# A change to a kernel

A Trainium2 kernel in raw Bass. Each change is traced through the code before it is run; then its result is given, and at the end why.

## The inputs

From the reference program:

~~~python
kernel_name = 'mk_adaln_d1_jaxref_r4_f8030c'
_drawn_inputs = setup_inputs
def setup_inputs(seed: int=0):
    np.random.seed(seed)
    _w = jnp.asarray
    def _L0_attn_setup():
        import jax, jax.numpy as jnp
        import numpy as np
        BATCH, SEQ, D_MODEL, D_STATE = (4, 1024, 512, 256)
        key = jax.random.key(seed)
        kx, kb, kc = jax.random.split(key, 3)
        x = jax.random.normal(kx, (BATCH, SEQ, D_MODEL), dtype=jnp.float32)
        B = jax.random.normal(kb, (D_STATE, D_MODEL), dtype=jnp.float32) * 0.01
        C = jax.random.normal(kc, (D_MODEL, D_STATE), dtype=jnp.float32) * 0.01
        D = jnp.zeros((D_MODEL,), dtype=jnp.float32)
        return {'x': x, 'B': B, 'C': C, 'D': D}
    _L0_attn_in = _L0_attn_setup()
    def _L0_ffn_setup():
        import jax, jax.numpy as jnp
        import numpy as np
        E = 8
        K = 2
        DIM = 512
        INTER = 352
        N_SHARED = 2
        STD = 0.02
        key = jax.random.key(seed)
        ks = jax.random.split(key, 9)
        B, S = (2, 512)
        return {'x': jax.random.normal(ks[0], (B, S, DIM), dtype=jnp.float32), 'gate_w': jax.random.normal(ks[1], (E, DIM), dtype=jnp.float32) * STD, 'router_bias': jnp.zeros((E,), dtype=jnp.float32), 'W1': jax.random.normal(ks[2], (E, DIM, INTER), dtype=jnp.float32) * STD, 'W3': jax.random.normal(ks[3], (E, DIM, INTER), dtype=jnp.float32) * STD, 'W2': jax.random.normal(ks[4], (E, INTER, DIM), dtype=jnp.float32) * STD, 'sw1': jax.random.normal(ks[5], (N_SHARED * INTER, DIM), dtype=jnp.float32) * STD, 'sw3': jax.random.normal(ks[6], (N_SHARED * INTER, DIM), dtype=jnp.float32) * STD, 'sw2': jax.random.normal(ks[7], (DIM, N_SHARED * INTER), dtype=jnp.float32) * STD}
    _L0_ffn_in = _L0_ffn_setup()
    _L0_c = _w((lambda *s: np.random.randn(*s).astype(np.float32) * 0.05)(1, 512))
    _L0_wmod = _w((lambda *s: np.random.randn(*s).astype(np.float32) * 0.05)(512, 6 * 512) * 512 ** (-0.5))
    _d = {'L0_attn_x': _L0_attn_in['x'], 'L0_attn_B': _L0_attn_in['B'], 'L0_attn_C': _L0_attn_in['C'], 'L0_attn_D': _L0_attn_in['D'], 'L0_ffn_gate_w': _L0_ffn_in['gate_w'], 'L0_ffn_router_bias': _L0_ffn_in['router_bias'], 'L0_ffn_W1': _L0_ffn_in['W1'], 'L0_ffn_W3': _L0_ffn_in['W3'], 'L0_ffn_W2': _L0_ffn_in['W2'], 'L0_ffn_sw1': _L0_ffn_in['sw1'], 'L0_ffn_sw3': _L0_ffn_in['sw3'], 'L0_ffn_sw2': _L0_ffn_in['sw2'], 'L0_c': _L0_c, 'L0_wmod': _L0_wmod}
    _x0 = _d['L0_attn_x']
    _d['L0_attn_x'] = jax.random.normal(jax.random.fold_in(jax.random.key(seed), 1), (1, 2048, 512), dtype=_x0.dtype)
    del _x0
    return _d
def setup_inputs(seed=0):
    import zlib
    import numpy as np
    out = dict(_drawn_inputs(seed))
    spreads = {'L0_attn_D': (0.0, 0.325), 'L0_ffn_router_bias': (0.0, 0.8)}
    factors = {'L0_attn_B': 6.532,
     'L0_attn_C': 6.521,
     'L0_ffn_gate_w': 8.0,
     'L0_ffn_W1': 7.96,
     'L0_ffn_W3': 7.806,
     'L0_ffn_W2': 7.794,
     'L0_ffn_sw1': 3.999,
     'L0_ffn_sw3': 3.911,
     'L0_ffn_sw2': 3.904}
    for name, (base, spread) in spreads.items():
        noise = np.random.default_rng([zlib.crc32(name.encode()), seed]).standard_normal(out[name].shape)
        drawn = base * np.exp(spread * noise) if base else spread * noise
        out[name] = jnp.asarray(drawn.astype(out[name].dtype))
    for name, factor in factors.items():
        out[name] = (out[name] * factor).astype(out[name].dtype)
    return out
~~~

## The kernel

This version passes the check below. Parts that the changes do not touch are left out, as marked.

~~~python
from contextlib import ExitStack
import concourse.bass as bass
from concourse import mybir
F32 = mybir.dt.float32
F32R = mybir.dt.float32r
BF16 = mybir.dt.bfloat16
I32 = mybir.dt.int32
U32 = mybir.dt.uint32
ALU = mybir.AluOpType
ACT = mybir.ActivationFunctionType
AX = mybir.AxisListType
P = 128
T, D, N, F, E = 2048, 512, 256, 352, 8
KD, KN = D // P, N // P
NT = T // P
NP = NT // 2
KF = -(-F // P)
FP = KF * P
UP = 2 * F
WSZ = KD * UP + KF * D
WDN = KD * UP
PIECES = [(0, WDN // 2), (WDN // 2, WDN), (WDN, WSZ)]
NW = len(PIECES)
SMAX = 2 * T // P + E
SMIN = 2 * T // P
R = T + P
KR, KM, KB = 12, 6, 9
UPA = UP + E
SH = KD * E
SHARED_A, SHARED_B = E + 1, E
CB = 2
NB = 2 * CB
EPS = 1e-5
BIG = 3.0e38
_sizes = [("ident", P), ("tri", P), ("ones", P), ("io", 2 * E), ("io8", 2 * E), ("eoff", E),
          ("steps", SMAX), ("thr", NT), ("even", SMAX // 2), ("jseq", E + 2), ("jseq0", E + 2),
          ("par", E + 4)]
COL, _at = {}, 0
for _n, _s in _sizes:
    COL[_n] = (_at, _at + _s)
    _at += _s
CW = _at
TB_ROW, TB_OFF = 0, SMAX
TB_NEED = TB_OFF + SMAX + 1
TB_ORDER = TB_NEED + SMAX + 1
TB_FIN = TB_ORDER + E + 2
TB_ITERS = TB_FIN + E + 2
TB_JEND = TB_ITERS + 1
TB_PAR = TB_ITERS + 2
TBW = TB_PAR + E + 4
def build(nc, x, ccol, wmod, bt, ct, dvec, gwt, rb, w_all, consts, out):
    hs = nc.dram_tensor("hs_rows", (T, D), F32, kind="Internal").ap()
    xs = nc.dram_tensor("xs_rows", (E * R + P, D), F32, kind="Internal").ap()
    ys = nc.dram_tensor("ys_rows", (SMAX * P, D), F32, kind="Internal").ap()
    xth = nc.dram_tensor("xt_high", (T, D), F32, kind="Internal").ap()
    xtl = nc.dram_tensor("xt_low", (T, D), F32, kind="Internal").ap()
    with ExitStack() as ctx:
        def sb(name, shape, dt=F32):
            return ctx.enter_context(nc.sbuf_tensor(name, shape, dt))
        def sem(name):
            return ctx.enter_context(nc.semaphore(name))
        bank = [ctx.enter_context(nc.psum_tensor(f"bank{i}", [P, 512], F32)) for i in range(8)]
        cst = sb("cst", [P, CW])
        def const(name):
            return cst[:, COL[name][0]:COL[name][1]]
# ... lines 66 to 68 left out
        x_all = sb("x_all", [P, NT, D])
        whi = sb("whi", [P, SH + 2 * WSZ], F32R)
        wlo = sb("wlo", [P, SH + 2 * WSZ], F32R)
        raw = sb("raw", [P, WSZ])
        mods = sb("mods", [P, 6, D])
# ... lines 74 to 86 left out
        zrow = sb("zrow", [P, D])
        tbuf = sb("tbuf", [P, 2, D])
        tmpa = sb("tmpa", [P, 2, D])
        h2 = sb("h2", [P, 2, D])
# ... lines 91 to 109 left out
        oh = sb("oh", [P, NT, 2, E])
# ... lines 111 to 116 left out
        mask = sb("mask", [P, 2, E], BF16)
        rbase = sb("rbase", [P, E])
        idx4 = [sb(f"idx4{b}", [P, 4], U32) for b in range(2)]
        idxb = sb("idxb", [P, 2 * NB], U32)
        sw = sb("sw", [P, NT, 2])
        den = sb("den", [P, NT])
        wts = sb("wts", [P, NT, 2])
        pos = sb("pos", [P, NT, 2])
        nE = sb("nE", [P, E])
        idx = [[sb(f"idx{j}{k}", [P, 1], U32) for k in range(2)] for j in range(2)]
# ... lines 127 to 129 left out
        tl = sb("tl", [P, E])
        cum = sb("cum", [P, E])
        base = sb("base", [P, E])
# ... lines 133 to 138 left out
        xah, xal = sb("xah", [P, 2, D], F32R), sb("xal", [P, 2, D], F32R)
# ... lines 140 to 144 left out
        gth, gtl = sb("gth", [P, FP], F32R), sb("gtl", [P, FP], F32R)
# ... lines 146 to 148 left out
        ybuf = tmpa
        hrow = [mods[:, 0:2, :], tmpa[:, :, :]]
        rowb = [raw[:, 2 * t * D:2 * t * D + 2 * D].rearrange("p (k d) -> p k d", k=2) for t in range(NB)]
        btr = xtf[:, :, :].rearrange("p b d -> p (b d)").rearrange("p (k n) -> p k n", k=KD)
        cga = h2
        dbc = a12[:, 1, :]
        silb = [gbuf[:, k * P:(k + 1) * P] for k in range(KF)] + [big3[:, 0:P]]
# ... lines 156 to 201 left out
        s_xts = sem("s_xts")
# ... lines 203 to 212 left out
        w_hi, w_raw, w_ready = [sem(f"w_hi{k}") for k in range(NW)], sem("w_raw"), sem("w_ready")
        q = {}
        for sec in "ASC":
            for n in ("xt", "xhi", "xlo", "up", "silu", "g", "gt", "ghi", "glo", "dn", "y", "idx"):
                q[sec, n] = sem(f"{n}_{sec}")
            q[sec, "xin"] = [sem(f"xin{j}_{sec}") for j in range(2)]
            q[sec, "ydma"] = [sem(f"ydma{j}_{sec}") for j in range(2)]
        s_gath = [sem(f"s_gath{j}") for j in range(2)]
        s_c2, s_c3, s_c4 = sem("s_c2"), sem("s_c3"), sem("s_c4")
        s_by, s_bx, s_bidx = sem("s_by"), sem("s_bx"), sem("s_bidx")
        s_brow = [sem(f"s_brow{t}") for t in range(NB)]
        s_b1, s_b2, s_b3, s_b4, s_bout = (sem(n) for n in ("s_b1", "s_b2", "s_b3", "s_b4", "s_bout"))
        block = ctx.enter_context(nc.Block())
        WM = [1, 0, 2, 4, 3, 5]
        SLOT, LOADED, MBANK = [0, 1, 2, 0, 1, 0], [16, 16, 16, 32, 32, 48], [0, 1, 0, 1, 7, 7]
# ... lines 228 to 248 left out
        def pairs_of_b(eng):
            return eng.value_load(ti[0:1, TB_ITERS:TB_ITERS + 1], min_val=NP - 2, max_val=SMAX // 2 - 2) + 2
# ... lines 251 to 262 left out
        def steps(eng, step, known, unrolled=False):
            for i in range(CB):
                for j in range(2):
                    step(i, j, None, "B")
            iters = known()
            for i in range(CB, CB + 2):
                for j in range(2):
                    step(i, j, None, "S")
            with eng.Fori(CB + 2, iters + (CB - 1)) as i:
                for j in range(2):
                    step(i, j, None, "S")
            for j in range(2):
                step(iters + (CB - 1), j, -1, "S")
            first = NP - 1 if unrolled else CB + 2
            for c in range(CB, first):
                for j in range(2):
                    step(iters + c, j, c, "C")
            if not unrolled:
                with eng.Fori(first, NP - 1) as c:
                    for j in range(2):
                        step(iters + c, j, c, "C")
            for j in range(2):
                step(iters + (NP - 1), j, NP - 1, "C")
            return iters
        @block.sync
        def _(sp):
# ... lines 289 to 341 left out
            def body(it, lo, hi):
                if lo == NP + 2:
                    sp.wait_ge(s_stp, NP)
                    sp.wait_ge(s_xts, 32 * (NP - 1))
                    for t in range(2):
                        load_x(t, t)
                    sp.wait_ge(s_nat, NP * 16)
                    sp.wait_ge(s_xd, NP)
                    rows_of_pair(NP - 2, 1)
                    sp.wait_ge(s_scat, 64 * (NP - 2))
                    rows_of_pair(NP - 1, 0)
                elif routes(lo, hi):
                    p = it - 4
                    left = value(sp, p * 64)
                    sp.wait_ge(s_nat, p * 16 + 16)
                    if lo > 4:
                        sp.wait_ge(s_scat, left)
                    rows_of_pair(p, 0)
                if live(3, lo, hi):
                    store_x(it - 3)
                if live(2, lo, hi):
                    p = it - 2
                    sp.wait_ge(s_h2, p * 2 + 2)
                    sp.dma_start(hs[bass.ds(p * 2 * P, 2 * P), :].rearrange("(b p) d -> p b d", p=P),
                                 h2[:, :, :]).then_inc(s_nat, 16)
# ... lines 367 to 382 left out
            def store_out(c, j):
                sp.wait_ge(s_c4, (c - CB) * 2 + (j + 1))
                sp.dma_start(out[bass.ds(c * (2 * P) + j * P, P), :], ybuf[:, j, :]).then_inc(q["C", "ydma"][j], 16)
            def store_first(t):
                sp.wait_ge(s_b4, t + 1)
                sp.dma_start(out[t * P:(t + 1) * P, :], rowb[t][:, 1, :]).then_inc(s_bout, 16)
# ... lines 389 to 425 left out
                    m = (c - CB) * 2 + j - 4
                    if 0 <= m < 2 * NB and m % 2 == 1:
                        store_first(m // 2)
            for c in (NP - 2, NP - 1):
                for j in range(2):
                    store_out(c, j)
            for j in range(2):
                sp.wait_ge(q["C", "ydma"][j], 16 * (NP - CB))
            sp.wait_ge(s_bout, 16 * NB)
        @block.gpsimd
        def _(pool):
            pool.memset(eps_t[:, :], EPS).then_inc(pchain, 1)
            pool.memset(mhalf[:, :], -0.5).then_inc(pchain, 1)
            pool.memset(zrow[:, :], 0.0).then_inc(pchain, 1)
            pool.memset(mone[:, :], -1.0).then_inc(s_mone, 1)
            pool.wait_ge(pchain, 3)
# ... lines 442 to 604 left out
            def gather(c, j):
                m = (c - CB) * 2 + j
                known, used = value(pool, m * 2 + 2), value(pool, m - 1)
                pool.wait_ge(s_tab, 1)
                pool.wait_ge(q["C", "idx"], known)
                if not (isinstance(c, int) and c == CB):
                    pool.wait_ge(s_c2, used)
                for k, dst in ((0, tbuf), (1, xtf)):
                    pool.indirect_dma_start(dst[:, j, :], None, ys[:, :],
                                            bass.IndirectOffsetOnAxis(ap=idx[j][k][:, :], axis=0)
                                            ).then_inc(s_gath[j], 16)
            def gather_first(t, k):
                pool.wait_ge(s_bidx, 1)
                pool.indirect_dma_start(rowb[t][:, k, :], None, ys[:, :],
                                        bass.IndirectOffsetOnAxis(ap=idxb[:, 2 * t + k:2 * t + k + 1], axis=0)
                                        ).then_inc(s_brow[t], 16)
            for j in range(2):
                gather(CB, j)
            for c in range(CB + 1, NP):
                for j in range(2):
                    gather(c, j)
                    n = (c - CB - 1) * 2 + j
                    if n == 0:
                        gather_first(0, 0)
                    if n + 1 < 2 * NB:
                        gather_first((n + 1) // 2, (n + 1) % 2)
        @block.scalar
        def _(act):
            def high(i, j, src):
                act.wait_ge(q["S", "xt"], (i - CB) * 2 + (j + 1))
                act.activation(xbh[:, j, :], src[:, :], ACT.Copy).then_inc(q["S", "xhi"], 1)
            def high_a(p, lo):
                act.wait_ge(s_h2T, p + 1)
                if lo > 3:
                    act.wait_ge(q["A", "up"], p * 2)
                    act.wait_ge(s_xts, p * 32)
                for j in range(2):
# ... lines 642 to 697 left out
            def body(it, lo, hi):
                if live(1, lo, hi) and lo != 3:
                    turned(it - 1, lo)
                if live(3, lo, hi):
                    p = it - 3
                    if lo < NP + 2:
                        high_a(p, lo)
                    if lo == 3:
                        turned(it - 1, lo)
                    if lo > NP:
                        scores(p - 1)
                    if lo == 3:
                        first_weights(2)
                    hidden(p, 0, lo)
                if live(1, lo, hi):
                    states(it - 1, lo)
                if live(0, lo, hi):
                    normalise(it)
                if live(3, lo, hi):
                    hidden(it - 3, 1, lo)
                    if lo < NP:
                        scores(it - 3)
# ... lines 720 to 749 left out
            def result(i, j):
                act.wait_ge(q["S", "dn"], i * 2 + (j + 1))
                if isinstance(i, int) and i == CB:
                    act.wait_ge(s_scat, 64 * (NP - 1))
                    act.wait_ge(s_scat2, 64)
                else:
                    act.wait_ge(q["S", "ydma"][j], (i - CB) * 16)
                act.activation(ybuf[:, j, :], bank[5 + j][:, :], ACT.Copy).then_inc(q["S", "y"], 1)
            def step(i, j, c, sec):
                first, last = sec == "B" and i + j == 0, sec == "C" and isinstance(c, int) and c * 2 + j == NT - 1
                if routed_next(i, j, c, sec):
                    act.wait_ge(q["S", "up"], i * 2 + j)
                    high(i + j, 1 - j, bank[j])
                act.wait_ge(q["S", "up"], i * 2 + (j + 1))
                if first:
                    act.wait_ge(q["A", "g"], NT)
                else:
                    act.wait_ge(q["S", "g"], i * 2 + j)
                act.activation(s1[:, :], bank[2][:, 0:F], ACT.Silu).then_inc(q["S", "silu"], 1)
                act.wait_ge(q["S", "gt"], i * 2 + (j + 1))
                if first:
                    act.wait_ge(q["A", "dn"], NT)
                else:
                    act.wait_ge(q["S", "dn"], i * 2 + j)
                act.activation(gth[:, :], bank[4][:, 0:FP], ACT.Copy).then_inc(q["S", "ghi"], 1)
                if (sec == "S" and not (isinstance(i, int) and i + j == CB)) or (sec == "C" and isinstance(c, int) and c + j == CB):
                    result(i - 1 + j, 1 - j)
            def known():
                act.wait_ge(s_tab, 1)
                return pairs_of_b(act)
            steps(act, step, known)
        @block.tensor
        def _(pe):
            def product(dst, pairs):
                n = len(pairs)
                for m, (ah, al, bh, bl) in enumerate(pairs):
# ... lines 786 to 801 left out
            def state_bias():
                pe.wait_ge(s_cols, 2)
                pe.wait_ge(l_bt, 16)
                for n in range(KN):
                    for k in range(KD):
                        mm = pe.matmul(bank[5][:, n:n + 1], btr[:, k, n * P:(n + 1) * P],
                                       cols[:, 0, k:k + 1], start=(k == 0), stop=(k == KD - 1))
                mm.then_inc(s_bsaT, 1)
            def transposes(dst, src):
                for k in range(KD):
                    mm = pe.transpose(dst[:, k * P:(k + 1) * P], src[:, k * P:(k + 1) * P], ident)
                return mm
            def up(sec, i, j, off, there=None, loaded=None):
                xh, xl = (xah, xal) if sec == "A" else (xbh, xbl)
                if loaded is not None:
                    pe.wait_ge(q["C", "xin"][j], loaded * 32)
                elif sec == "A":
                    pe.wait_ge(q["A", "xlo"], i * 2 + (j + 1))
                else:
                    pe.wait_ge(q["S", "xlo"], (i - CB) * 2 + (j + 1))
                for m in range(KD):
                    a = slice(m * P, (m + 1) * P)
                    if there and m % (KD // 2) == 0:
                        pe.wait_ge(w_ready, there[m // (KD // 2)])
                    for h in range(2):
                        if sec == "A":
                            w, n = m * UPA + h * (E + F), F + (1 - h) * E
                        else:
                            w, n = off + (SH + m * UP + h * F), F
                        wh, wl = whi[:, bass.ds(w, n)], wlo[:, bass.ds(w, n)]
                        dst = bank[2 + h][:, 0:n]
                        pe.matmul(dst, xh[:, j, a], wh, start=(m == 0), stop=False)
                        pe.matmul(dst, xh[:, j, a], wl, start=False, stop=False)
                        mm = pe.matmul(dst, xl[:, j, a], wh, start=False, stop=(m == KD - 1))
                mm.then_inc(q[sec, "up"], 1)
            def down(sec, i, j, off, to, there=None):
                pe.wait_ge(q[sec, "glo"], i * 2 + (j + 1))
                if there:
                    pe.wait_ge(w_ready, there)
                for m in range(KF):
                    a = slice(m * P, (m + 1) * P)
                    w = off + (SH + WDN + m * D)
                    wh, wl = whi[:, bass.ds(w, D)], wlo[:, bass.ds(w, D)]
                    dst = bank[to + j][:, :]
                    pe.matmul(dst, gth[:, a], wh, start=(m == 0), stop=False)
                    pe.matmul(dst, gth[:, a], wl, start=False, stop=False)
                    mm = pe.matmul(dst, gtl[:, a], wh, start=False, stop=(m == KF - 1))
                mm.then_inc(q[sec, "dn"], 1)
            def turn_g(dst):
                for m in range(KF):
                    mm = pe.transpose(dst[:, m * P:(m + 1) * P], gbuf[:, m * P:(m + 1) * P], ident)
                return mm
# ... lines 854 to 999 left out
                for k in range(2):
                    pe.reg_mov(need_up[k], need + (k + 1))
                pe.reg_mov(need_dn[j], need + NW)
            def step(i, j, c, sec):
                first, last = sec == "B" and i + j == 0, sec == "C" and isinstance(c, int) and c * 2 + j == NT - 1
                off, before = WSZ, WSZ
                if sec != "B":
                    off = pe.snap(off_b[j], min_val=0, max_val=WSZ)
                    if not (isinstance(i, int) and i + j == CB):
                        before = pe.snap(off_b[1 - j], min_val=0, max_val=WSZ)
                if routed_next(i, j, c, sec):
                    pe.wait_ge(q["A", "y"], NT)
                    if sec == "S" and not (isinstance(i, int) and i + j == CB):
                        pe.wait_ge(q["S", "xlo"], (i - CB) * 2 + j)
                    turn(i + j, 1 - j, bank[j])
                if first:
                    pe.wait_ge(q["A", "g"], NT)
                    pe.wait_ge(s_lg, NT)
                else:
                    pe.wait_ge(q["S", "g"], i * 2 + j)
                up("S", i, j, off, [NW + 1, NW + 2] if sec == "B" else need_up,
                   i + 1 if sec == "B" else c + 1 if sec == "C" else None)
                if first:
                    ranks(NP - 1)
                    last_tile(NP - 1, NP + 3)
                else:
                    if isinstance(i, int):
                        if CB * 2 >= i * 2 + j - 2 > 0:
                            pe.wait_ge(s_by, i * 2 + j - 2)
                        elif i * 2 + j - 2 > 0:
                            pe.wait_ge(q["S", "y"], i * 2 + j - 2 - NB)
                    elif c is None or isinstance(c, int) and (c - CB) * 2 + j <= 2:
                        pe.wait_ge(q["S", "y"], i * 2 + (j - 2 - NB))
                    else:
                        pe.wait_ge(q["C", "y"], c * 2 + (j - 2 - NB))
                    down("S", i - 1 + j, 1 - j, before, 5, 2 * NW if before is WSZ else need_dn[1 - j])
                if sec == "B" and i + j == CB:
                    pe.wait_ge(s_tab, 1)
                    look_up(0, 0)
                elif sec == "S":
                    look_up(i * 2 + (j + 1 - NB), 1 - j)
                elif sec == "C" and isinstance(c, int) and c + j == CB:
                    pe.reg_mov(off_b[1], off_b[0])
                    pe.reg_mov(need_dn[1], need_dn[0])
                if first:
                    pe.wait_ge(q["A", "glo"], NT)
                pe.wait_ge(q["S", "g"], i * 2 + (j + 1))
                turn_g(bank[4]).then_inc(q["S", "gt"], 1)
            iters = steps(pe, step, lambda: pairs_of_b(pe))
            pe.wait_ge(q["C", "y"], NT - 2 - NB)
            down("S", iters + (NP - 1), 1, pe.snap(off_b[1], min_val=0, max_val=WSZ), 5)
        @block.vector
        def _(dve):
            count = [0]
            def link(ins, wait=True):
                count[0] += 1
                ins.then_inc(chain, 1)
                if wait:
                    dve.wait_ge(chain, count[0])
# ... lines 1059 to 1136 left out
            S, J = SMAX, E + 2
# ... lines 1138 to 1153 left out
                link(dve.scalar_tensor_tensor(nE[:, :], rbase[:, :], -float(P), const("eoff"), ALU.add, ALU.subtract))
# ... lines 1155 to 1346 left out
            link(dve.tensor_scalar(rbase[:, :], const("eoff"), float(P), None, ALU.add), False)
# ... lines 1348 to 1385 left out
                body(it, 5, NP - 1)
            for it in range(NP, NP + 3):
                body(it, it, it)
            def routed():
                n = NT * 2
                ty = state[:, 0:n * E].rearrange("p (t k e) -> p t k e", k=2, e=E)
                yp = state[:, n * E:n * E + n].rearrange("p (t k) -> p t k", k=2)
                scores = sc[:, :, :].unsqueeze(2).to_broadcast([P, NT, 2, E])
                bases = base[:, :].unsqueeze(1).unsqueeze(1).to_broadcast([P, NT, 2, E])
                link(dve.tensor_tensor(ty, oh[:, :, :, :], scores, ALU.mult))
                link(dve.tensor_tensor(base[:, :], cum[:, :], tl[:, :], ALU.subtract), False)
                link(dve.tensor_reduce(sw[:, :, :], ty, AX.X, ALU.add))
                link(dve.scalar_tensor_tensor(base[:, :], base[:, :], float(P), const("eoff"),
                                              ALU.mult, ALU.subtract))
                link(dve.tensor_tensor(den[:, :], sw[:, :, 0], sw[:, :, 1], ALU.add), False)
                link(dve.tensor_tensor(base[:, :], base[:, :], lead[:, 0:E], ALU.subtract))
                link(dve.tensor_scalar(den[:, :], den[:, :], 1e-12, None, ALU.max), False)
                link(dve.tensor_tensor(ty, oh[:, :, :, :], bases, ALU.mult))
                link(dve.reciprocal(den[:, :], den[:, :]), False)
                link(dve.tensor_reduce(yp, ty, AX.X, ALU.add))
                link(dve.tensor_tensor(wts[:, :, :], sw[:, :, :],
                                       den[:, :].unsqueeze(2).to_broadcast([P, NT, 2]), ALU.mult), False)
                link(dve.tensor_tensor(pos[:, :, :], pos[:, :, :], yp, ALU.add))
                dve.tensor_copy(idxb[:, :].rearrange("p (t k) -> p t k", k=2),
                                pos[:, 0:NB, :]).then_inc(s_bidx, 1)
            def offsets(c, j):
                if not (isinstance(c, int) and c == CB):
                    dve.wait_ge(s_gath[j], (c - CB) * 32)
                for k in range(2):
                    dve.tensor_copy(idx[j][k][:, :], pos[:, bass.ds(c * 2 + j, 1), k]).then_inc(q["C", "idx"], 1)
            def finish_b(t):
                y = bank[5 + t % 2][:, :]
                dve.wait_ge(q["S", "dn"], t + 1)
                dve.tensor_tensor(y, y, mods[:, 5, :], ALU.mult).then_inc(s_bx, 1)
                dve.wait_ge(s_bx, t + 1)
                dve.tensor_tensor(x_all[:, t, :], y, x_all[:, t, :], ALU.add).then_inc(s_by, 1)
            def finish_first(t, half):
                y0, y1, w = rowb[t][:, 0, :], rowb[t][:, 1, :], [wts[:, t:t + 1, k] for k in range(2)]
                if half == 0:
                    dve.wait_ge(s_brow[t], 32)
                    dve.tensor_scalar(y0, y0, w[0], None, ALU.mult).then_inc(s_b1, 1)
                    dve.wait_ge(s_b1, t + 1)
                    dve.scalar_tensor_tensor(y1, y1, w[1], y0, ALU.mult, ALU.add).then_inc(s_b2, 1)
                else:
                    dve.wait_ge(s_b2, t + 1)
                    dve.tensor_tensor(y1, y1, mods[:, 5, :], ALU.mult).then_inc(s_b3, 1)
                    dve.wait_ge(s_b3, t + 1)
                    dve.tensor_tensor(y1, y1, x_all[:, t, :], ALU.add).then_inc(s_b4, 1)
            def finish(i, c, j, iters):
                dve.wait_ge(q["S", "dn"], i * 2 + (j + 1))
                xt = x_all[:, c * 2 + j, :]
                y, n = ybuf[:, j, :], (c - CB) * 2 + (j + 1)
                dve.wait_ge(s_gath[j], (c - CB) * 32 + 32)
                if c == CB:
                    dve.wait_ge(q["S", "ydma"][j], iters * 16)
                else:
                    dve.wait_ge(q["C", "ydma"][j], (c - CB) * 16)
                w = [wts[:, c * 2 + j:c * 2 + j + 1, k] for k in range(2)]
                dve.scalar_tensor_tensor(y, tbuf[:, j, :], w[0], bank[5 + j][:, :],
                                         ALU.mult, ALU.add).then_inc(q["C", "y"], 1)
                dve.wait_ge(q["C", "y"], n)
                dve.scalar_tensor_tensor(y, xtf[:, j, :], w[1], y, ALU.mult, ALU.add).then_inc(s_c2, 1)
                dve.wait_ge(s_c2, n)
                dve.tensor_tensor(y, y, mods[:, 5, :], ALU.mult).then_inc(s_c3, 1)
                dve.wait_ge(s_c3, n)
                dve.tensor_tensor(y, y, xt, ALU.add).then_inc(s_c4, 1)
            held = []
            def step(i, j, c, sec):
                first, last = sec == "B" and i + j == 0, sec == "C" and c * 2 + j == NT - 1
                if routed_next(i, j, c, sec):
                    dve.wait_ge(q["S", "up"], i * 2 + j)
                    lows(i + j, 1 - j, bank[j])
                if sec == "B" and i * 2 + j == 1:
                    dve.wait_ge(q["A", "y"], NT)
                    table_rows()
                s0 = sec == "S" and isinstance(i, int) and i + j == CB
                if s0:
                    routed()
                dve.wait_ge(q["S", "silu"], i * 2 + (j + 1))
                dve.wait_ge(q["S", "up"], i * 2 + (j + 1))
                if first:
                    dve.wait_ge(q["A", "gt"], NT)
                else:
                    dve.wait_ge(q["S", "gt"], i * 2 + j)
                if first:
                    route(NP - 1, NP + 3, *range(KM + 1, KR))
                dve.tensor_tensor(gbuf[:, 0:F], s1[:, :], bank[3][:, 0:F], ALU.mult).then_inc(q["S", "g"], 1)
                m = (c - CB) * 2 + j - 3 if sec == "C" else -1
                if 0 <= m < 2 * NB:
                    finish_first(m // 2, m % 2)
                if sec == "B" and i * 2 + j == 1:
                    table_rest()
                if first:
                    finish_a(NP - 1, 1, NP + 3)
                dve.wait_ge(q["S", "ghi"], i * 2 + (j + 1))
                if first:
                    dve.wait_ge(q["A", "dn"], NT)
                else:
                    dve.wait_ge(q["S", "dn"], i * 2 + j)
                dve.tensor_tensor(gtl[:, :], bank[4][:, 0:FP], gth[:, :].bitcast(F32),
                                  ALU.subtract).then_inc(q["S", "glo"], 1)
                if sec == "B" and not first or s0:
                    finish_b(i * 2 + j - 1)
                if sec == "S" and isinstance(i, int) and i == CB + 1:
                    offsets(CB, j)
                if sec == "C" and c + j > CB:
                    finish(i - 1 + j, c - 1 + j, 1 - j, held[0])
                    if not last:
                        offsets(c + j, 1 - j)
            def known():
                held.append(pairs_of_b(dve))
                return held[0]
            route(NP - 1, NP + 3, *range(KM + 1))
            iters = steps(dve, step, known, True)
            finish(iters + (NP - 1), NP - 1, 1, iters)
def kernel(L0_attn_x, L0_attn_B, L0_attn_C, L0_attn_D, L0_ffn_gate_w, L0_ffn_router_bias, L0_ffn_W1,
           L0_ffn_W3, L0_ffn_W2, L0_ffn_sw1, L0_ffn_sw3, L0_ffn_sw2, L0_c, L0_wmod):
    import numpy as np
# ... lines 1504 to 1520 left out
    const = np.zeros((P, CW), f)
# ... lines 1522 to 1526 left out
    put("io", np.tile(np.arange(E), 2))
    put("io8", np.tile(np.arange(E) + E, 2))
# ... lines 1529 to 1549 left out
    args = [nc.dram_tensor(k, a.shape, mybir.dt.from_np(a.dtype), kind="ExternalInput").ap()
            for k, a in arrays.items()]
    res = nc.dram_tensor("out", (T, D), F32, kind="ExternalOutput").ap()
# ... lines 1553 to 1556 left out
~~~

## The check

Each version is built for the chip and then run in the instruction-level simulator with its race detector on. The run must end, and the outputs must be finite and agree with the reference within bounds. A version can fail by a data race, a semaphore race, a deadlock, NaN or inf, wrong values, a read of memory that it has not written, or a refusal by the build. The simulator fills memory that was never written with NaN and refuses most reads of bytes that still belong to an earlier tile.

## Change 1, to the kernel above

~~~diff
--- before.py
+++ after.py
@@ -35,6 +35,9 @@
 _sizes = [("ident", P), ("tri", P), ("ones", P), ("io", 2 * E), ("io8", 2 * E), ("eoff", E),
           ("steps", SMAX), ("thr", NT), ("even", SMAX // 2), ("jseq", E + 2), ("jseq0", E + 2),
           ("par", E + 4)]
+NL = 2
+FIRST_LAST = [*range(NB), *range(NT - NL, NT)]
+WEIGH_AT = [3, 4, 6, 7, 9, 10]
 COL, _at = {}, 0
 for _n, _s in _sizes:
     COL[_n] = (_at, _at + _s)
@@ -117,7 +120,7 @@
         mask = sb("mask", [P, 2, E], BF16)
         rbase = sb("rbase", [P, E])
         idx4 = [sb(f"idx4{b}", [P, 4], U32) for b in range(2)]
-        idxb = sb("idxb", [P, 2 * NB], U32)
+        idxb = sb("idxb", [P, 2 * (NB + NL)], U32)
         sw = sb("sw", [P, NT, 2])
         den = sb("den", [P, NT])
         wts = sb("wts", [P, NT, 2])
@@ -149,6 +152,8 @@
         ybuf = tmpa
         hrow = [mods[:, 0:2, :], tmpa[:, :, :]]
         rowb = [raw[:, 2 * t * D:2 * t * D + 2 * D].rearrange("p (k d) -> p k d", k=2) for t in range(NB)]
+        rowb += [h2, mods[:, 0:2, :]]
+        gth_b, gtl_b = xah[:, 0, 0:FP], xah[:, 1, 0:FP]
         btr = xtf[:, :, :].rearrange("p b d -> p (b d)").rearrange("p (k n) -> p k n", k=KD)
         cga = h2
         dbc = a12[:, 1, :]
@@ -213,14 +218,17 @@
         w_hi, w_raw, w_ready = [sem(f"w_hi{k}") for k in range(NW)], sem("w_raw"), sem("w_ready")
         q = {}
         for sec in "ASC":
-            for n in ("xt", "xhi", "xlo", "up", "silu", "g", "gt", "ghi", "glo", "dn", "y", "idx"):
+            for n in (("y", "idx") if sec == "C" else
+                      ("xt", "xhi", "xlo", "up", "silu", "g", "gt", "ghi", "glo", "dn", "y")):
                 q[sec, n] = sem(f"{n}_{sec}")
             q[sec, "xin"] = [sem(f"xin{j}_{sec}") for j in range(2)]
             q[sec, "ydma"] = [sem(f"ydma{j}_{sec}") for j in range(2)]
         s_gath = [sem(f"s_gath{j}") for j in range(2)]
         s_c2, s_c3, s_c4 = sem("s_c2"), sem("s_c3"), sem("s_c4")
         s_by, s_bx, s_bidx = sem("s_by"), sem("s_bx"), sem("s_bidx")
-        s_brow = [sem(f"s_brow{t}") for t in range(NB)]
+        s_brow = [sem(f"s_brow{t}") for t in range(NB + NL)]
+        s_b0, s_lx, s_lout, s_lup, s_ldn = (sem(n) for n in ("s_b0", "s_lx", "s_lout", "s_lup", "s_ldn"))
+        s_ly = [sem(f"s_ly{t}") for t in range(NL)]
         s_b1, s_b2, s_b3, s_b4, s_bout = (sem(n) for n in ("s_b1", "s_b2", "s_b3", "s_b4", "s_bout"))
         block = ctx.enter_context(nc.Block())
         WM = [1, 0, 2, 4, 3, 5]
@@ -426,11 +434,17 @@
                     m = (c - CB) * 2 + j - 4
                     if 0 <= m < 2 * NB and m % 2 == 1:
                         store_first(m // 2)
-            for c in (NP - 2, NP - 1):
-                for j in range(2):
-                    store_out(c, j)
             for j in range(2):
-                sp.wait_ge(q["C", "ydma"][j], 16 * (NP - CB))
+                store_out(NP - 2, j)
+            for t, cuts in enumerate((1, 2)):
+                for h in range(cuts):
+                    w = slice(h * (D // cuts), (h + 1) * (D // cuts))
+                    sp.wait_ge(s_ly[t], h + 1)
+                    sp.dma_start(out[(NT - NL + t) * P:(NT - NL + t + 1) * P, w],
+                                 rowb[NB + t][:, 1, w]).then_inc(s_lout, 16)
+            for j in range(2):
+                sp.wait_ge(q["C", "ydma"][j], 16 * (NP - CB - 1))
+            sp.wait_ge(s_lout, 48)
             sp.wait_ge(s_bout, 16 * NB)
         @block.gpsimd
         def _(pool):
@@ -614,20 +628,21 @@
                                             bass.IndirectOffsetOnAxis(ap=idx[j][k][:, :], axis=0)
                                             ).then_inc(s_gath[j], 16)
             def gather_first(t, k):
-                pool.wait_ge(s_bidx, 1)
+                pool.wait_ge(s_bidx, 2)
+                if t == NB + 1:
+                    pool.wait_ge(s_xts, 32 * NP)
                 pool.indirect_dma_start(rowb[t][:, k, :], None, ys[:, :],
                                         bass.IndirectOffsetOnAxis(ap=idxb[:, 2 * t + k:2 * t + k + 1], axis=0)
                                         ).then_inc(s_brow[t], 16)
             for j in range(2):
                 gather(CB, j)
-            for c in range(CB + 1, NP):
+            for c in range(CB + 1, NP - 1):
                 for j in range(2):
                     gather(c, j)
                     n = (c - CB - 1) * 2 + j
-                    if n == 0:
-                        gather_first(0, 0)
-                    if n + 1 < 2 * NB:
-                        gather_first((n + 1) // 2, (n + 1) % 2)
+                    if n < NB + NL:
+                        for k in range(2):
+                            gather_first(n, k)
         @block.scalar
         def _(act):
             def high(i, j, src):
@@ -755,29 +770,42 @@
                 else:
                     act.wait_ge(q["S", "ydma"][j], (i - CB) * 16)
                 act.activation(ybuf[:, j, :], bank[5 + j][:, :], ACT.Copy).then_inc(q["S", "y"], 1)
+            def weigh(t):
+                act.wait_ge(s_brow[t], 32)
+                act.wait_ge(s_bidx, 2)
+                act.wait_ge(s_xts, 32 * NP)
+                at_ = FIRST_LAST[t]
+                act.activation(rowb[t][:, 0, :], rowb[t][:, 0, :], ACT.Identity, bias=zrow[:, 0:1],
+                               scale=wts[:, at_:at_ + 1, 0]).then_inc(s_b0, 1)
             def step(i, j, c, sec):
                 first, last = sec == "B" and i + j == 0, sec == "C" and isinstance(c, int) and c * 2 + j == NT - 1
                 if routed_next(i, j, c, sec):
                     act.wait_ge(q["S", "up"], i * 2 + j)
                     high(i + j, 1 - j, bank[j])
-                act.wait_ge(q["S", "up"], i * 2 + (j + 1))
+                if last:
+                    act.wait_ge(s_lup, 1)
+                else:
+                    act.wait_ge(q["S", "up"], i * 2 + (j + 1))
                 if first:
                     act.wait_ge(q["A", "g"], NT)
                 else:
                     act.wait_ge(q["S", "g"], i * 2 + j)
                 act.activation(s1[:, :], bank[2][:, 0:F], ACT.Silu).then_inc(q["S", "silu"], 1)
+                k = (c - CB) * 2 + j if sec == "C" else -1
+                if k in WEIGH_AT:
+                    weigh(WEIGH_AT.index(k))
                 act.wait_ge(q["S", "gt"], i * 2 + (j + 1))
                 if first:
                     act.wait_ge(q["A", "dn"], NT)
-                else:
+                elif not last:
                     act.wait_ge(q["S", "dn"], i * 2 + j)
-                act.activation(gth[:, :], bank[4][:, 0:FP], ACT.Copy).then_inc(q["S", "ghi"], 1)
+                act.activation(gth_b if last else gth[:, :], bank[4][:, 0:FP], ACT.Copy).then_inc(q["S", "ghi"], 1)
                 if (sec == "S" and not (isinstance(i, int) and i + j == CB)) or (sec == "C" and isinstance(c, int) and c + j == CB):
                     result(i - 1 + j, 1 - j)
             def known():
                 act.wait_ge(s_tab, 1)
                 return pairs_of_b(act)
-            steps(act, step, known)
+            steps(act, step, known, True)
         @block.tensor
         def _(pe):
             def product(dst, pairs):
@@ -811,7 +839,7 @@
                 for k in range(KD):
                     mm = pe.transpose(dst[:, k * P:(k + 1) * P], src[:, k * P:(k + 1) * P], ident)
                 return mm
-            def up(sec, i, j, off, there=None, loaded=None):
+            def up(sec, i, j, off, there=None, loaded=None, apart=False):
                 xh, xl = (xah, xal) if sec == "A" else (xbh, xbl)
                 if loaded is not None:
                     pe.wait_ge(q["C", "xin"][j], loaded * 32)
@@ -819,11 +847,12 @@
                     pe.wait_ge(q["A", "xlo"], i * 2 + (j + 1))
                 else:
                     pe.wait_ge(q["S", "xlo"], (i - CB) * 2 + (j + 1))
-                for m in range(KD):
+                for m, h in [(m, h) for h in range(2) for m in range(KD)] if apart else [
+                        (m, h) for m in range(KD) for h in range(2)]:
                     a = slice(m * P, (m + 1) * P)
-                    if there and m % (KD // 2) == 0:
+                    if there and m % (KD // 2) == 0 and h == 0:
                         pe.wait_ge(w_ready, there[m // (KD // 2)])
-                    for h in range(2):
+                    if True:
                         if sec == "A":
                             w, n = m * UPA + h * (E + F), F + (1 - h) * E
                         else:
@@ -833,12 +862,28 @@
                         pe.matmul(dst, xh[:, j, a], wh, start=(m == 0), stop=False)
                         pe.matmul(dst, xh[:, j, a], wl, start=False, stop=False)
                         mm = pe.matmul(dst, xl[:, j, a], wh, start=False, stop=(m == KD - 1))
+                    if apart and h == 0 and m == KD - 1:
+                        mm.then_inc(s_lup, 1)
                 mm.then_inc(q[sec, "up"], 1)
-            def down(sec, i, j, off, to, there=None):
+            def down_last(i, off):
+                pe.wait_ge(q["S", "glo"], i * 2 + 2)
+                for h in range(2):
+                    dst = bank[6 + h][:, h * (D // 2):(h + 1) * (D // 2)]
+                    for m in range(KF):
+                        a = slice(m * P, (m + 1) * P)
+                        w = off + (SH + WDN + m * D + h * (D // 2))
+                        wh, wl = whi[:, bass.ds(w, D // 2)], wlo[:, bass.ds(w, D // 2)]
+                        pe.matmul(dst, gth_b[:, a], wh, start=(m == 0), stop=False)
+                        pe.matmul(dst, gth_b[:, a], wl, start=False, stop=False)
+                        mm = pe.matmul(dst, gtl_b[:, a], wh, start=False, stop=(m == KF - 1))
+                    mm.then_inc(s_ldn, 1)
+            def down(sec, i, j, off, to, there=None, between=None):
                 pe.wait_ge(q[sec, "glo"], i * 2 + (j + 1))
                 if there:
                     pe.wait_ge(w_ready, there)
                 for m in range(KF):
+                    if between and m == 1:
+                        between()
                     a = slice(m * P, (m + 1) * P)
                     w = off + (SH + WDN + m * D)
                     wh, wl = whi[:, bass.ds(w, D)], wlo[:, bass.ds(w, D)]
@@ -1000,6 +1045,9 @@
                 for k in range(2):
                     pe.reg_mov(need_up[k], need + (k + 1))
                 pe.reg_mov(need_dn[j], need + NW)
+            def hidden_turned(i, j):
+                pe.wait_ge(q["S", "g"], i * 2 + (j + 1))
+                turn_g(bank[4]).then_inc(q["S", "gt"], 1)
             def step(i, j, c, sec):
                 first, last = sec == "B" and i + j == 0, sec == "C" and isinstance(c, int) and c * 2 + j == NT - 1
                 off, before = WSZ, WSZ
@@ -1018,7 +1066,7 @@
                 else:
                     pe.wait_ge(q["S", "g"], i * 2 + j)
                 up("S", i, j, off, [NW + 1, NW + 2] if sec == "B" else need_up,
-                   i + 1 if sec == "B" else c + 1 if sec == "C" else None)
+                   i + 1 if sec == "B" else c + 1 if sec == "C" else None, last)
                 if first:
                     ranks(NP - 1)
                     last_tile(NP - 1, NP + 3)
@@ -1032,7 +1080,8 @@
                         pe.wait_ge(q["S", "y"], i * 2 + (j - 2 - NB))
                     else:
                         pe.wait_ge(q["C", "y"], c * 2 + (j - 2 - NB))
-                    down("S", i - 1 + j, 1 - j, before, 5, 2 * NW if before is WSZ else need_dn[1 - j])
+                    down("S", i - 1 + j, 1 - j, before, 5, 2 * NW if before is WSZ else need_dn[1 - j],
+                         (lambda: hidden_turned(i, j)) if last else None)
                 if sec == "B" and i + j == CB:
                     pe.wait_ge(s_tab, 1)
                     look_up(0, 0)
@@ -1043,11 +1092,11 @@
                     pe.reg_mov(need_dn[1], need_dn[0])
                 if first:
                     pe.wait_ge(q["A", "glo"], NT)
-                pe.wait_ge(q["S", "g"], i * 2 + (j + 1))
-                turn_g(bank[4]).then_inc(q["S", "gt"], 1)
+                if not last:
+                    hidden_turned(i, j)
             iters = steps(pe, step, lambda: pairs_of_b(pe))
             pe.wait_ge(q["C", "y"], NT - 2 - NB)
-            down("S", iters + (NP - 1), 1, pe.snap(off_b[1], min_val=0, max_val=WSZ), 5)
+            down_last(iters + (NP - 1), pe.snap(off_b[1], min_val=0, max_val=WSZ))
         @block.vector
         def _(dve):
             count = [0]
@@ -1386,17 +1435,19 @@
                 body(it, 5, NP - 1)
             for it in range(NP, NP + 3):
                 body(it, it, it)
-            def routed():
+            def routed(half):
                 n = NT * 2
                 ty = state[:, 0:n * E].rearrange("p (t k e) -> p t k e", k=2, e=E)
                 yp = state[:, n * E:n * E + n].rearrange("p (t k) -> p t k", k=2)
                 scores = sc[:, :, :].unsqueeze(2).to_broadcast([P, NT, 2, E])
                 bases = base[:, :].unsqueeze(1).unsqueeze(1).to_broadcast([P, NT, 2, E])
-                link(dve.tensor_tensor(ty, oh[:, :, :, :], scores, ALU.mult))
-                link(dve.tensor_tensor(base[:, :], cum[:, :], tl[:, :], ALU.subtract), False)
-                link(dve.tensor_reduce(sw[:, :, :], ty, AX.X, ALU.add))
-                link(dve.scalar_tensor_tensor(base[:, :], base[:, :], float(P), const("eoff"),
-                                              ALU.mult, ALU.subtract))
+                if half == 0:
+                    link(dve.tensor_tensor(ty, oh[:, :, :, :], scores, ALU.mult))
+                    link(dve.tensor_tensor(base[:, :], cum[:, :], tl[:, :], ALU.subtract), False)
+                    link(dve.tensor_reduce(sw[:, :, :], ty, AX.X, ALU.add))
+                    link(dve.scalar_tensor_tensor(base[:, :], base[:, :], float(P), const("eoff"),
+                                                  ALU.mult, ALU.subtract))
+                    return
                 link(dve.tensor_tensor(den[:, :], sw[:, :, 0], sw[:, :, 1], ALU.add), False)
                 link(dve.tensor_tensor(base[:, :], base[:, :], lead[:, 0:E], ALU.subtract))
                 link(dve.tensor_scalar(den[:, :], den[:, :], 1e-12, None, ALU.max), False)
@@ -1406,8 +1457,9 @@
                 link(dve.tensor_tensor(wts[:, :, :], sw[:, :, :],
                                        den[:, :].unsqueeze(2).to_broadcast([P, NT, 2]), ALU.mult), False)
                 link(dve.tensor_tensor(pos[:, :, :], pos[:, :, :], yp, ALU.add))
-                dve.tensor_copy(idxb[:, :].rearrange("p (t k) -> p t k", k=2),
-                                pos[:, 0:NB, :]).then_inc(s_bidx, 1)
+                for t, n, a in ((0, NB, 0), (NB, NL, NT - NL)):
+                    dve.tensor_copy(idxb[:, 2 * t:2 * t + 2 * n].rearrange("p (t k) -> p t k", k=2),
+                                    pos[:, a:a + n, :]).then_inc(s_bidx, 1)
             def offsets(c, j):
                 if not (isinstance(c, int) and c == CB):
                     dve.wait_ge(s_gath[j], (c - CB) * 32)
@@ -1419,21 +1471,32 @@
                 dve.tensor_tensor(y, y, mods[:, 5, :], ALU.mult).then_inc(s_bx, 1)
                 dve.wait_ge(s_bx, t + 1)
                 dve.tensor_tensor(x_all[:, t, :], y, x_all[:, t, :], ALU.add).then_inc(s_by, 1)
-            def finish_first(t, half):
-                y0, y1, w = rowb[t][:, 0, :], rowb[t][:, 1, :], [wts[:, t:t + 1, k] for k in range(2)]
-                if half == 0:
-                    dve.wait_ge(s_brow[t], 32)
-                    dve.tensor_scalar(y0, y0, w[0], None, ALU.mult).then_inc(s_b1, 1)
-                    dve.wait_ge(s_b1, t + 1)
-                    dve.scalar_tensor_tensor(y1, y1, w[1], y0, ALU.mult, ALU.add).then_inc(s_b2, 1)
-                else:
+            def combine(t, part):
+                y0, y1, at_ = rowb[t][:, 0, :], rowb[t][:, 1, :], FIRST_LAST[t]
+                if part == 0:
+                    dve.wait_ge(s_b0, t + 1)
+                    dve.scalar_tensor_tensor(y1, y1, wts[:, at_:at_ + 1, 1], y0, ALU.mult, ALU.add).then_inc(s_b2, 1)
+                elif part == 1:
                     dve.wait_ge(s_b2, t + 1)
                     dve.tensor_tensor(y1, y1, mods[:, 5, :], ALU.mult).then_inc(s_b3, 1)
+                else:
                     dve.wait_ge(s_b3, t + 1)
-                    dve.tensor_tensor(y1, y1, x_all[:, t, :], ALU.add).then_inc(s_b4, 1)
+                    dve.tensor_tensor(y1, y1, x_all[:, at_, :], ALU.add).then_inc(s_b4, 1)
+            def finish_last(t, h, cuts):
+                w = slice(h * (D // cuts), (h + 1) * (D // cuts))
+                y, r, n = bank[5 + t + h][:, w], rowb[NB + t][:, 1, w], t + h + 1
+                dve.tensor_tensor(y, y, mods[:, 5, w], ALU.mult).then_inc(s_lx, 1)
+                dve.wait_ge(s_lx, n)
+                dve.wait_ge(s_b4, NB + t + 1)
+                dve.tensor_tensor(r, y, r, ALU.add).then_inc(s_ly[t], 1)
+            def finish_out(c, j):
+                y, n = ybuf[:, j, :], (c - CB) * 2 + (j + 1)
+                dve.wait_ge(s_c2, n)
+                dve.tensor_tensor(y, y, mods[:, 5, :], ALU.mult).then_inc(s_c3, 1)
+                dve.wait_ge(s_c3, n)
+                dve.tensor_tensor(y, y, x_all[:, c * 2 + j, :], ALU.add).then_inc(s_c4, 1)
             def finish(i, c, j, iters):
                 dve.wait_ge(q["S", "dn"], i * 2 + (j + 1))
-                xt = x_all[:, c * 2 + j, :]
                 y, n = ybuf[:, j, :], (c - CB) * 2 + (j + 1)
                 dve.wait_ge(s_gath[j], (c - CB) * 32 + 32)
                 if c == CB:
@@ -1445,10 +1508,8 @@
                                          ALU.mult, ALU.add).then_inc(q["C", "y"], 1)
                 dve.wait_ge(q["C", "y"], n)
                 dve.scalar_tensor_tensor(y, xtf[:, j, :], w[1], y, ALU.mult, ALU.add).then_inc(s_c2, 1)
-                dve.wait_ge(s_c2, n)
-                dve.tensor_tensor(y, y, mods[:, 5, :], ALU.mult).then_inc(s_c3, 1)
-                dve.wait_ge(s_c3, n)
-                dve.tensor_tensor(y, y, xt, ALU.add).then_inc(s_c4, 1)
+                if n > 1:
+                    finish_out(c, j)
             held = []
             def step(i, j, c, sec):
                 first, last = sec == "B" and i + j == 0, sec == "C" and c * 2 + j == NT - 1
@@ -1459,8 +1520,9 @@
                     dve.wait_ge(q["A", "y"], NT)
                     table_rows()
                 s0 = sec == "S" and isinstance(i, int) and i + j == CB
-                if s0:
-                    routed()
+                b3 = sec == "B" and i * 2 + j == NB - 1
+                if b3:
+                    routed(0)
                 dve.wait_ge(q["S", "silu"], i * 2 + (j + 1))
                 dve.wait_ge(q["S", "up"], i * 2 + (j + 1))
                 if first:
@@ -1470,9 +1532,14 @@
                 if first:
                     route(NP - 1, NP + 3, *range(KM + 1, KR))
                 dve.tensor_tensor(gbuf[:, 0:F], s1[:, :], bank[3][:, 0:F], ALU.mult).then_inc(q["S", "g"], 1)
-                m = (c - CB) * 2 + j - 3 if sec == "C" else -1
-                if 0 <= m < 2 * NB:
-                    finish_first(m // 2, m % 2)
+                if b3:
+                    routed(1)
+                m = (c - CB) * 2 + j - 3 if sec == "C" else -2
+                if m == -1:
+                    finish_out(CB, 0)
+                if m >= 0:
+                    for n in range(2 * m, 2 * m + 2):
+                        combine(n // 3, n % 3)
                 if sec == "B" and i * 2 + j == 1:
                     table_rest()
                 if first:
@@ -1480,24 +1547,30 @@
                 dve.wait_ge(q["S", "ghi"], i * 2 + (j + 1))
                 if first:
                     dve.wait_ge(q["A", "dn"], NT)
-                else:
+                elif not last:
                     dve.wait_ge(q["S", "dn"], i * 2 + j)
-                dve.tensor_tensor(gtl[:, :], bank[4][:, 0:FP], gth[:, :].bitcast(F32),
+                dve.tensor_tensor(gtl_b if last else gtl[:, :], bank[4][:, 0:FP],
+                                  (gth_b if last else gth[:, :]).bitcast(F32),
                                   ALU.subtract).then_inc(q["S", "glo"], 1)
                 if sec == "B" and not first or s0:
                     finish_b(i * 2 + j - 1)
                 if sec == "S" and isinstance(i, int) and i == CB + 1:
                     offsets(CB, j)
-                if sec == "C" and c + j > CB:
+                if last:
+                    dve.wait_ge(q["S", "dn"], i * 2 + j)
+                    finish_last(0, 0, 1)
+                elif sec == "C" and c + j > CB:
                     finish(i - 1 + j, c - 1 + j, 1 - j, held[0])
-                    if not last:
+                    if c + j < NP - 1:
                         offsets(c + j, 1 - j)
             def known():
                 held.append(pairs_of_b(dve))
                 return held[0]
             route(NP - 1, NP + 3, *range(KM + 1))
             iters = steps(dve, step, known, True)
-            finish(iters + (NP - 1), NP - 1, 1, iters)
+            for h in range(2):
+                dve.wait_ge(s_ldn, h + 1)
+                finish_last(1, h, 2)
 def kernel(L0_attn_x, L0_attn_B, L0_attn_C, L0_attn_D, L0_ffn_gate_w, L0_ffn_router_bias, L0_ffn_W1,
            L0_ffn_W3, L0_ffn_W2, L0_ffn_sw1, L0_ffn_sw3, L0_ffn_sw2, L0_c, L0_wmod):
     import numpy as np
~~~

### Trace

1. The diff in order.
- Constants: `NL = 2`, `FIRST_LAST = [0,1,2,3,14,15]`, `WEIGH_AT = [3,4,6,7,9,10]`.
- `idxb` grows from 8 to 12 columns. `rowb` gains `h2` and `mods[:, 0:2, :]`. `gth_b`/`gtl_b` lie in `xah`.
- Semaphores: section C keeps only `y`, `idx`, `xin`, `ydma`. New are two `s_brow`, `s_b0`, `s_lx`, `s_lout`, `s_lup`, `s_ldn`, and two `s_ly`.
- Sync: tiles 14 and 15 are stored from `rowb[4]`, `rowb[5]`.
- Pool: ring gathers end at c=6; `gather_first` covers six tiles.
- Scalar: `weigh`, an unrolled C section, and a changed last step.
- Tensor: `apart`, `down_last` in banks 6 and 7, and `between`.
- Vector: `routed` is split and moved to B step 3; `combine`, `finish_last` and `finish_out` are new.

2. Semaphore budget. Section C drops ten names (12 to 2). The additions are 2+5+2 = 9, so the total falls by one. Every printed use of a C name is `xin`, `ydma`, `y` or `idx`; `up`, `down`, silu and g use `q["S", ...]`. The total cannot exceed the old one. `idxb` grows by 16 bytes per partition.

3. `routed` at B step 3. `table_rest()` ran at B step 1, two DVE steps before. Half 0 produces `sw` and the scaled `base`; both waited links cover the unwaited one, because `chain` counts every link. Half 1 rewrites `ty` after the `sw` reduction, which half 0 waited for. The `wts` write is an unwaited link followed by the waited `pos` link, whose count includes it. The two `idxb` copies then bring `s_bidx` to 2, and both readers wait for 2. The copies fill columns 0:8 from `pos[:, 0:4]` and 8:12 from `pos[:, 14:16]`; t=4 reads columns 8 and 9. Uses of `state` in left-out lines are not visible.

4. C indices, k=(c-2)*2+j, 0..11. `combine` at k≥3 takes n=2(k-3), 2(k-3)+1.
- k=3: (0,0),(0,1). k=4: (0,2),(1,0). k=6: (2,0),(2,1). k=7: (2,2),(3,0). k=9: (4,0),(4,1). k=10: (4,2),(5,0). k=11: (5,1),(5,2).
- Part 0 therefore falls at k=3,4,6,7,9,10, exactly `WEIGH_AT`. `s_b0` reaches t+1 in the same order.

5. Can these waits form a cycle? At n=t Pool first runs `gather` with m=t+2, needing idx 2t+6 and `s_c2` t+1. DVE finishes tile number t+1 at k=t+1, where `offsets` for m=t+2 also runs. For t=5 that is k=6, while ACT weighs t=5 at k=10. For t=0 it is k=1 against k=3. DVE issues g before `combine`, and ACT issues silu before `weigh`. No cycle.

6. Ring counts. `finish` runs at k=1..10, tiles 4..13. `offsets` stops at c+j=6, matching gathers up to c=6. For n=1 `finish_out` is deferred to k=2 (`m == -1`) and precedes `finish(…, CB, 1)`, so `s_c3` and `s_c4` rise in tile order. Stores c=2..6 give 80 on each `ydma`, and the final wait is 16*(8-2-1)=80. The sync loop's earlier stores are partly left out; the printed tail keeps only NP-2.

7. Raw rows are filled sooner: tile 2 (columns 2048..3071) at n=2, tile 3 at n=3. Could raw still hold weights? The first such gather follows `s_c2`≥1. That stands behind the dn of C step 0, whose `down` waited on `need_dn`, all three pieces. 4*1024=4096 fits 4352 columns. Closed.

8. `h2` and `mods[:, 0:2]` as targets. Sync waits `s_nat` for all pairs before the last rows are read back. ACT's first `result` waits `s_scat` 448 and `s_scat2` 64, all eight pairs, and `s_c2` follows it through dn and store ordering. The `mods` gather also waits `s_xts` 256. `store_x` runs to pair 7, so 256 is reached. The product uses `mods[:, 5, :]`, untouched.

9. `weigh` operands: bias `zrow[:, 0:1]` and scale `wts[:, at_:at_ + 1, 0]` are [128,1] fp32 in SBUF; the Trainium skill allows pointer scale and bias on ScalarE. `zrow` is memset by Pool, which waits `pchain` 3 before the gathers that `s_brow` reports, so ACT is ordered after it. Its reuse in left-out lines is not visible.

10. Last `up`. With `apart`, h=0 runs m=0..3 in bank 2 and increments `s_lup`, then h=1 fills bank 3. The `there` waits fire at h=0 only, m=0 and 2, before any use. ACT reads bank 2 while PE writes bank 3. Different banks may be used together by the skill's PSUM page. DVE waits silu and full `up` before reading bank 3. ACT sees `last` because C is now unrolled; PE's final c is the integer NP-1.

11. `between` at m=1. PE has three matmuls in bank 5, then waits g 2i+2. Does DVE need that dn first? Its g needs silu, up and the previous gt only; its preceding `finish` is for tile 13, whose down was in PE step 10. Transposes go to bank 4, whose previous readers passed at the glo wait heading `down`. Bank 5's group stays open, and the transposes clear bits in bank 4 only.

12. ACT and DVE skip the dn wait on the last tile, while PE still reads `gth`/`gtl`. The writes go to `xah[:, 0, 0:384]` and `xah[:, 1, 0:384]`, F32R. ACT waited for `s_xts` 256 in `weigh`, so the pair stores have read `xah`, and the A matmuls are behind `q["A", …]` waits. DVE follows through ghi. `down_last` waits glo 2i+2, then reads both. Closed.

13. `down_last` banks. PE waits C `y` 10: tile 13's read of bank 6. Bank 5 for tile 14 waited y 9, tile 12's read. h=0 uses bank 6 columns 0:256, h=1 bank 7 columns 256:512; each starts its own group. `finish_last(1, h, 2)` reads `bank[6 + h]` at the same columns after `s_ldn` h+1, while PE may write the other bank. The largest weight column ends at SH+2*WSZ, in bounds. Bank 7's earlier use is modulation and left-out work, before C's many DVE to PE waits.

14. Tail counts. `s_lx` waits are 1, 2, 3. `s_b4` waits are 5 and 6, supplied at k=10 and k=11. `s_ly[0]` gets 1, `s_ly[1]` gets 2. Three stores give `s_lout` 48. In-place fp32 PSUM products have one PSUM input, legal on VectorE. Output rows 14 and 15 are covered once each.

15. Weighing: no printed line yields a fault. The riskiest new access is the last hidden tile in `xah` while PE still consumes tile 14; `act.wait_ge(s_xts, 32 * NP)` in `weigh`, with separate buffers, closes it. Residual risk lies in left-out uses of `state`, `zrow`, `h2` and bank 7. The forecast is a pass.

Verdict before the run: it passes the check (chance of passing: 80 in 100).

### Result

The version passed the check. It also gave the right result on a Trainium2 chip.

## Why change 1 passed

A near version failed with a data race:

~~~text
PsumBankConflict: PSUM bank conflict (core 0): DVE READ(bank6) and the earlier PE WRITE(bank6) both use PSUM bank 6, partitions 0-31, and nothing orders them: the earlier instruction is PE instruction #3093 and engine DVE is only synchronized with PE instructions through #3084.
Prior Instruction I-5741 :  PE Matmult out=[dt.float32@bank6_set+256:[[512, 128], [1, 256]]] in=[dt.float32r@whi_set:R[PE_tmp_5735][[8736, 128], [1, 256]], dt.float32r@xah_set+768:[[1024, 128], [1, 128]]] start_tensor_calc=False stop_tensor_calc=True tile_size=(128, 128) tile_position=(0, 0)  update:S[s_ldn]++1
[cut]
~~~

From that version to this one:

~~~diff
--- before.py
+++ after.py
@@ -869,5 +869,5 @@
                 pe.wait_ge(q["S", "glo"], i * 2 + 2)
                 for h in range(2):
-                    dst = bank[6][:, h * (D // 2):(h + 1) * (D // 2)]
+                    dst = bank[6 + h][:, h * (D // 2):(h + 1) * (D // 2)]
                     for m in range(KF):
                         a = slice(m * P, (m + 1) * P)
@@ -1485,5 +1485,5 @@
             def finish_last(t, h, cuts):
                 w = slice(h * (D // cuts), (h + 1) * (D // cuts))
-                y, r, n = bank[5 + t][:, w], rowb[NB + t][:, 1, w], t + h + 1
+                y, r, n = bank[5 + t + h][:, w], rowb[NB + t][:, 1, w], t + h + 1
                 dve.tensor_tensor(y, y, mods[:, 5, w], ALU.mult).then_inc(s_lx, 1)
                 dve.wait_ge(s_lx, n)
~~~

The change cuts the last tile's down product into two halves so that Vector can scale half 0 while Tensor computes half 1. That overlap is the easiest place to break. `pe.matmul` for h=1 has no wait on Vector, and Vector starts half 0 after `s_ldn` 1. The line `dst = bank[6 + h][:, h * (D // 2):(h + 1) * (D // 2)]` puts the halves in banks 6 and 7, and `bank[5 + t + h][:, w]` reads them there.

In the near version both halves lay in `bank[6]`, in disjoint columns. Its message names the Matmult into `bank6_set+256` that updates `s_ldn`, so the second half's last one, #3093, against a DVE read of bank 6 synchronized only through #3084. The gap of 9 is exactly one half, KF=3 times three matmuls. The DVE access is likely half 0's multiply, since `finish_last(1, 0, 2)` waits only for `s_ldn` 1.

The deciding rule is in the Trainium skill's PSUM page: Tensor and Vector may not use one bank and quadrant at once, even at disjoint columns, and the chip does not arbitrate. The message names bank 6 and partitions 0-31, which is one quadrant. Before half 0, `pe.wait_ge(q["C", "y"], NT - 2 - NB)`, that is 10, covers tile 13's read of bank 6.

The trace in hindsight. Step 13 decided it: halves in bank 6 and bank 7, with Vector reading one "while PE may write the other bank". Step 15 then ranked the `xah` reuse as riskiest, though the near failure sits at the bank split.

Step 2 is false: "so the total falls by one". Section C drops ten names but keeps `idx`, and sections A and S each drop `idx`, so 12 semaphores go and 9 come, a fall of three.

Step 10 gives a false reason: "ACT sees `last` because C is now unrolled". `steps` ends with `step(iters + (NP - 1), j, NP - 1, "C")` in both forms, so `last` is seen without unrolling. Unrolling is needed for `k in WEIGH_AT`, where `c` must be an integer.

Steps 7, 8, 9 and 13 rested partly on left-out lines: the weight loading into `raw`, the final scatters, and the uses of `zrow` and bank 7. Step 3 left the uses of `state` open. The simulator pass settles those doubts for this run, and the right result on the chip agrees.

To carry over. When a product is split so that Vector drains one half while Tensor writes the next, check that the halves lie in different PSUM banks, not just different columns of one bank.
